# A change to a kernel

A Trainium2 kernel in Tile for eight cores. Each change is traced through the code before it is run; then its result is given, and at the end why.

## The inputs

From the reference program:

~~~python
kernel_name = 'mk_decoder_postln_d1_seqx_r4_4ea1a5'
~~~

The reference program's inputs, by name, type and shape, before any split over the cores:

~~~text
x: bfloat16 [4, 512, 512]
ctx_1024: bfloat16 [4, 512, 256]
L0_attn_Wq: bfloat16 [512, 1024]
L0_attn_Wk: bfloat16 [512, 1024]
L0_attn_Wv: bfloat16 [512, 2048]
L0_attn_Wg: bfloat16 [512, 2048]
L0_attn_Ws: bfloat16 [512, 1024]
L0_attn_Wo: bfloat16 [2048, 512]
L0_attn_g_norm_weight: bfloat16 [128]
L0_xattn_Wq: bfloat16 [128, 256]
L0_xattn_bq: bfloat16 [128]
L0_xattn_Wk: bfloat16 [128, 256]
L0_xattn_bk: bfloat16 [128]
L0_ffn_w_gate: bfloat16 [2048, 512]
L0_ffn_w_up: bfloat16 [2048, 512]
L0_ffn_w_down: bfloat16 [512, 2048]
~~~

## The kernel

This version passes the check below. Lines that stand in the diff are not repeated here, as marked.

~~~python
# ... lines 1 to 3 stand in the diff
from concourse import mybir
from concourse.libnrt import PhysicalAddress, get_dma_mask_from_physical
F32 = mybir.dt.float32
BF = mybir.dt.bfloat16
F16 = mybir.dt.float16
AF = mybir.ActivationFunctionType
ALU = mybir.AluOpType
AX = mybir.AxisListType
G8 = [list(range(8))]
PAIR = ("core_a", "core_b")
ALL = ("core_a", "core_b", "hbm")
LN_EPS = 1e-5
MAGIC = 1536.0
def input_shard_spec():
    return {
        "x": (PAIR, None, None),
        "ctx_1024": (PAIR, None, None),
        "L0_attn_Wq": (None, "hbm"),
        "L0_attn_Wk": (None, "hbm"),
        "L0_attn_Ws": (None, "hbm"),
        "L0_attn_Wv": (None, "hbm"),
        "L0_attn_Wg": (None, "hbm"),
        "L0_attn_Wo": ("hbm", None),
        "L0_ffn_w_down": (None, ALL),
    }
def _hadamard(n):
    h = np.ones((1, 1), np.float32)
    while h.shape[0] < n:
        h = np.block([[h, h], [h, -h]])
    return h
def kernel(tc, ins, outs):
    nc = tc.nc
# ... lines 36 to 55 stand in the diff
        tc.psum_pool(name="ps", bufs=1) as ps,
    ):
        def pmm(dt=F32, shape=(128, 512)):
            return ps.tile(list(shape), dt, tag="mm", bufs=3, name="mm")
        def pss():
            return ps.tile([128, 512], F32, tag="s", bufs=2, name="s")
# ... lines 62 to 157 stand in the diff
            nc.gpsimd.memset(Hk[c][:], 0.0)
# ... lines 159 to 183 stand in the diff
                    sl = slice(p * 128, (p + 1) * 128)
                    for cc in range(c):
                        nc.tensor.matmul(hp[:, sl], k_sb[:, cc, sl], E[:, cc, sl], start=cc == 0, stop=cc == c - 1)
                hpv = hp[:].rearrange("k (p m) -> k p m", p=4)
                nc.scalar.copy(Hk[c][0:64, :, 0:64], hpv[0:64, :, 0:64])
                nc.scalar.copy(Hk[c][64:128, :, 64:128], hpv[64:128, :, 64:128])
                for j in range(2):
                    hp = pmm()
                    for pp in range(2):
                        p = 2 * j + pp
                        for cc in range(c):
                            nc.tensor.matmul(hp[:, pp * 256:(pp + 1) * 256], E[:, cc, p * 128:(p + 1) * 128], v_sb[:, cc, p * 256:(p + 1) * 256], start=cc == 0, stop=cc == c - 1)
                    hpv = hp[:].rearrange("m (p v) -> m p v", p=2)
                    nc.scalar.copy(Hv[c][0:64, 2 * j:2 * j + 2, 0:128], hpv[0:64, :, 0:128])
                    nc.scalar.copy(Hv[c][64:128, 2 * j:2 * j + 2, 128:256], hpv[64:128, :, 128:256])
            okp = pac()
            for p in range(4):
                if c:
                    nc.tensor.matmul(okp[:, p * 128:(p + 1) * 128], qT[:, p, tsl], Hk[c][:, p, :], start=True, stop=False)
# ... lines 203 to 241 stand in the diff
                b0 = (p % 2) * 256
                if c:
# ... lines 244 to 278 stand in the diff
                for arm in tc.SwitchCoreId([mybir.EngineType.Pool], n=128):
# ... lines 280 to 290 stand in the diff
        def ffn_weights():
# ... lines 292 to 298 stand in the diff
            msg = sb.tile([128, 4], F32, name="msg")
            nc.vector.tensor_copy(msg[:], q_[:])
            msgs = sb.tile([128, 8, 4], F32, name="msgs")
            with tc.collective(replica_groups=G8, shared_outs=[msgs[:]], sems=1) as cc:
                (sem,) = cc.sems
                inc = cc.remote_dma_broadcast_einops(msgs[:], msg[:], remote_sem=sem, repeat="R p f -> S p R f")
                cc.wait_inc(sem, inc, acquire=[msgs[:]])
            mean = sb.tile([128, 4], F32, name="mean")
            nc.vector.tensor_reduce(mean[:], msgs[:].rearrange("p r f -> p f r"), axis=AX.X, op=ALU.add)
            mc = sb.tile([128, 4], F32, name="mc")
            nc.vector.tensor_scalar(mc[:], mean[:], 1.0 / (2048 * 512), 1e-5, op0=ALU.mult, op1=ALU.max)
            nc.vector.tensor_scalar(thr[:, 0:3], mc[:, 0:3], 0.5, None, op0=ALU.mult)
            nc.vector.tensor_scalar(thr[:, 3:6], mc[:, 0:3], -0.5, None, op0=ALU.mult)
            mine = wk.tile([128, 2, 1024], BF, name="mine", tag="b4", bufs=6)
# ... lines 313 to 321 stand in the diff
                    for h in range(2):
                        p_ = pmm(BF, (128, 4, 128))
                        for k in range(4):
                            nc.tensor.transpose(p_[:, k, :], tv[:, h, k, :], ident)
                        nc.vector.tensor_copy(mv[:, :, h, :], p_[:])
                else:
                    tv = tern[:].rearrange("p (k h i) -> p k h i", k=4, h=2)
                    for h in range(2):
                        p_ = pmm(BF, (128, 4, 128))
                        for k in range(4):
                            nc.tensor.transpose(p_[:, k, :], tv[:, k, h, :], ident)
                        nc.vector.tensor_copy(mined[:, h * 512:(h + 1) * 512].rearrange("p (k n) -> p k n", k=4), p_[:])
            for dst, src in ((every[:].rearrange("p r a b -> p r (a b)"), mine[:].rearrange("p a b -> p (a b)")), (everyd[:], mined[:])):
                with tc.collective(replica_groups=G8, shared_outs=[dst], sems=1) as cc:
                    (sem,) = cc.sems
                    inc = cc.remote_dma_broadcast_einops(dst, src, remote_sem=sem, repeat="R p f -> S p R f")
                    cc.wait_inc(sem, inc, acquire=[dst])
            sc = sb.tile([128, 4], F32, name="fsc")
            nc.vector.tensor_scalar(sc[:, 0:1], mc[:, 0:1], -0.5, None, op0=ALU.mult)
            nc.vector.scalar_tensor_tensor(sc[:, 1:2], mc[:, 0:1], 0.5 / (2048.0 ** 0.5), mc[:, 1:2], op0=ALU.mult, op1=ALU.mult)
            nc.vector.tensor_scalar(sc[:, 2:3], mc[:, 2:3], -1.0 / 128, None, op0=ALU.mult)
            return sc
        aT = sb.tile([128, 4, 512], BF, name="aT")
        def xattn_map():
            cT = wk.tile([128, 2, 512], BF, name="cT", tag="b2", bufs=8)
            for k in range(2):
                p_ = pmm(BF, (128, 4, 128))
                for c in range(4):
                    nc.tensor.transpose(p_[:, c, :], ctx_sb[:, c, k * 128:(k + 1) * 128], ident)
                nc.vector.tensor_copy(cT[:, k, :].rearrange("p (c n) -> p c n", c=4), p_[:])
            wT_ = sb.tile([128, 2, 2, 128], BF, name="xwT")
            p_ = pmm(BF, (128, 4, 128))
            for i in range(2):
                for k in range(2):
                    nc.tensor.transpose(p_[:, 2 * i + k, :], wqk[:, i, k * 128:(k + 1) * 128], ident)
            nc.vector.tensor_copy(wT_[:].rearrange("p i k d -> p (i k) d"), p_[:])
            hl = []
            for i in range(2):
# ... lines 360 to 369 stand in the diff
            (qh, ql), (kh, kl) = hl
            at = wk.tile([128, 4, 512], BF, name="at", tag="b4", bufs=6)
            for m in range(4):
                sl = slice(m * 128, (m + 1) * 128)
                e_ = pmm()
                nc.tensor.matmul(e_[:], qh[:, sl], kh[:], start=True, stop=False)
                nc.tensor.matmul(e_[:], qh[:, sl], kl[:], start=False, stop=False)
# ... lines 377 to 383 stand in the diff
                nc.vector.reciprocal(rc[:], sm[:])
                nc.vector.tensor_scalar(at[:, m, :], pe[:], rc[:], None, op0=ALU.mult)
            for k in range(4):
                p_ = pmm(BF, (128, 4, 128))
                for m in range(4):
                    nc.tensor.transpose(p_[:, m, :], at[:, m, k * 128:(k + 1) * 128], ident)
                nc.vector.tensor_copy(aT[:, k, :].rearrange("p (m n) -> p m n", m=4), p_[:])
        def layernorm(dst, src, nm):
            st = wk.tile([128, 6], F32, name="st")
            nc.vector.bn_stats(st[:], src)
            mv = wk.tile([128, 2], F32, name="mv")
            nc.vector.bn_aggr(mv[:], st[:])
            ve = wk.tile([128, 1], F32, name="ve")
            nc.vector.tensor_scalar(ve[:], mv[:, 1:2], LN_EPS, None, op0=ALU.add)
            rstd = wk.tile([128, 1], F32, name="rstd")
            nc.gpsimd.tensor_tensor(rstd[:], ve[:], mhalf[:, 0:1], op=ALU.pow)
            nc.vector.tensor_scalar(dst, src, mv[:, 0:1], rstd[:], op0=ALU.subtract, op1=ALU.mult)
        def transpose4(dst, src):
# ... lines 402 to 421 stand in the diff
            am = wk.tile([128, 1], F32, name="am")
            nc.vector.tensor_reduce(am[:], x2[:], axis=AX.X, op=ALU.max, apply_absolute_value=True)
            am2 = wk.tile([128, 1], F32, name="am2")
# ... lines 425 to 437 stand in the diff
            for j in range(4):
                ga, ua = pss(), pss()
                for a, dst in ((0, ga), (1, ua)):
# ... lines 441 to 449 stand in the diff
            for j in range(4):
# ... lines 451 to 465 stand in the diff
                for g in range(4):
                    nc.tensor.matmul(zs[j][:, g * 128:(g + 1) * 128], yT[:, 4 * j + g, :], HK, start=True, stop=True)
                nc.vector.tensor_reduce(za[:, j:j + 1], zs[j][:], axis=AX.X, op=ALU.max, apply_absolute_value=True)
            zm = wk.tile([128, 1], F32, name="zm")
            nc.vector.tensor_reduce(zm[:], za[:], axis=AX.X, op=ALU.max)
            zt = wk.tile([128, 1], F32, name="zt")
            nc.vector.tensor_scalar(zt[:], zm[:], fsc[:, 1:2], 1e-5, op0=ALU.mult, op1=ALU.max)
            zr = wk.tile([128, 1], F32, name="zr")
            nc.vector.reciprocal(zr[:], zt[:])
            zq = wk.tile([128, 1], F32, name="zq")
            nc.vector.tensor_scalar(zq[:], zr[:], fsc[:, 1:2], 128.0, op0=ALU.mult, op1=ALU.mult)
            dq = wk.tile([128, 1], F32, name="dq")
            nc.vector.tensor_scalar(dq[:], zt[:], fsc[:, 2:3], None, op0=ALU.mult)
# ... lines 479 to 488 stand in the diff
                for g in range(8):
                    nc.tensor.transpose(p_[:, g, :], z16[:, 8 * j + g, :], ident16[:])
                nc.vector.tensor_scalar(zT[:, 8 * j:8 * j + 8, :], p_[:], MAGIC, 127.0, op0=ALU.subtract, op1=ALU.min)
# ... lines 492 to 500 stand in the diff
                (sem,) = cc.sems
                inc = cc.remote_dma_broadcast_einops(allo[:], fin[:], remote_sem=sem, repeat="R p f -> S p R f")
                cc.wait_inc(sem, inc, acquire=[allo[:]])
            ov = out[:, :, :].rearrange("b (c hf q) d -> c q b hf d", c=4, hf=2)
# ... lines 505 to 517 stand in the diff
~~~

## The check

Each version is built for the chip and then run in the instruction-level simulator with its race detector on. The run must end, and the outputs must be finite and agree with the reference within bounds. A version can fail by a data race, a semaphore race, a deadlock, NaN or inf, wrong values, a read of memory that it has not written, or a refusal by the build. The simulator fills memory that was never written with NaN and refuses most reads of bytes that still belong to an earlier tile. Tile gives a tile its slot at its first write; tiles of one tag take their slots in the order in which the code first writes them, while other ready work may be reordered; a deadlock over slots is found when the kernel is built.

## Change 1, to the kernel above

~~~diff
--- before.py
+++ after.py
@@ -1,3 +1,4 @@
+import ml_dtypes
 import numpy as np
 import concourse.bass as bass
 import concourse.tile as tile
@@ -36,20 +37,25 @@
     out = outs[0]
     x, ctx = ins["x"], ins["ctx_1024"]
     eye = np.eye(128, dtype=np.float32)
-    swap = np.roll(eye, 64, axis=1)
     consts = np.concatenate(
         [
-            _hadamard(128),
-            np.kron(_hadamard(16), np.eye(8, dtype=np.float32)),
             eye,
             np.triu(np.ones((128, 128), np.float32)),
             np.ones((128, 128), np.float32),
+            _hadamard(128),
+            np.kron(_hadamard(16), np.eye(8, dtype=np.float32)),
         ],
         axis=1,
     )
-    perms = np.concatenate([np.concatenate([eye, swap], 1), np.concatenate([swap, eye], 1)], 0)
-    const_tab = nc.inline_tensor(consts, name="const_tab")
-    perm_tab = nc.inline_tensor(perms, name="perm_tab")
+    def perm_of(h):
+        p = np.roll(eye, 64 * h, axis=0)
+        own, oth = p[:, 0:64], p[:, 64:128]
+        z = np.zeros((128, 64), np.float32)
+        half = [np.concatenate(t, 1) * 0.5 for t in ((own, z), (z, own), (oth, z), (z, oth))]
+        return np.concatenate([p] + half, 1)
+    perms = np.concatenate([perm_of(0), perm_of(1)], 0)
+    const_tab = nc.inline_tensor(consts.astype(ml_dtypes.bfloat16), name="const_tab")
+    perm_tab = nc.inline_tensor(perms.astype(ml_dtypes.bfloat16), name="perm_tab")
     with (
         tc.sbuf_pool(name="sb", bufs=1) as sb,
         tc.sbuf_pool(name="wk", bufs=2) as wk,
@@ -62,96 +68,47 @@
         def pac():
             return ps.tile([128, 512], F32, tag="acc", bufs=3, name="acc")
         cst = sb.tile([128, 640], BF, name="cst")
-        nc.gpsimd.dma_start(out=cst[:], in_=const_tab[:, :])
-        H128, HK, ident, triu, ones = (cst[:, i * 128:(i + 1) * 128] for i in range(5))
-        x_sb = sb.tile([128, 4, 512], BF, name="x_sb")
-        for hf in range(2):
-            nc.sync.dma_start(out=x_sb[:, 2 * hf:2 * hf + 2, :], in_=x[0, 256 * hf:256 * hf + 256, :].rearrange("(c p) d -> p c d", p=128))
+        nc.sync.dma_start(out=cst[:], in_=const_tab[:, :])
+        ident, triu, ones, H128, HK = (cst[:, i * 128:(i + 1) * 128] for i in range(5))
         def load_w(name, n, eng):
             t = wk.tile([128, 4, n], BF, name="w_" + name, tag="b4" if n == 512 else "b8", bufs=6 if n == 512 else 2)
             eng.dma_start(out=t[:], in_=ins["L0_attn_" + name][:, :].rearrange("(k p) n -> p k n", p=128))
             return t
+        x_sb = sb.tile([128, 4, 512], BF, name="x_sb")
+        for hf in range(2):
+            nc.sync.dma_start(out=x_sb[:, 2 * hf:2 * hf + 2, :], in_=x[0, 256 * hf:256 * hf + 256, :].rearrange("(c p) d -> p c d", p=128))
         Ws = load_w("Ws", 512, nc.scalar)
+        Wk = load_w("Wk", 512, nc.sync)
         Wq = load_w("Wq", 512, nc.sync)
-        Wk = load_w("Wk", 512, nc.sync)
-        perm = sb.tile([128, 256], BF, name="perm")
-        pid = nc.gpsimd.partition_id()
-        hb = pid % 2
-        nc.gpsimd.dma_start(out=perm[:], in_=perm_tab[bass.ds(hb * 128, 128), :])
+        ctx_sb = wk.tile([128, 4, 256], BF, name="ctx_sb", tag="b2", bufs=8)
+        nc.gpsimd.dma_start(out=ctx_sb[:], in_=ctx[0, :, :].rearrange("(c p) d -> p c d", p=128))
+        wqk = sb.tile([128, 2, 256], BF, name="wqk")
+        nc.gpsimd.dma_start(out=wqk[:, 0, :], in_=ins["L0_xattn_Wq"][:, :])
+        nc.gpsimd.dma_start(out=wqk[:, 1, :], in_=ins["L0_xattn_Wk"][:, :])
         Wv = load_w("Wv", 1024, nc.sync)
-        Wg = load_w("Wg", 1024, nc.sync)
-        w3 = [wk.tile([128, 1024], BF, name="w3_%d" % i, tag="b2", bufs=8) for i in range(3)]
+        w3 = sb.tile([128, 3, 1024], BF, name="w3")
         pid_s = nc.sync.partition_id()
         for a, nm in enumerate(["L0_ffn_w_gate", "L0_ffn_w_up"]):
             rows = ins[nm][:, :].rearrange("(h s m l) d -> s m h l d", h=16, s=8, m=2)
             for m in range(2):
-                nc.sync.dma_start(out=w3[a][:, m * 512:(m + 1) * 512], in_=rows[bass.ds(pid_s, 1), m])
-        nc.sync.dma_start(out=w3[2][:].rearrange("p (h d) -> p h d", h=4), in_=ins["L0_ffn_w_down"][:, :].rearrange("(h p) d -> p h d", p=128))
+                nc.sync.dma_start(out=w3[:, a, m * 512:(m + 1) * 512], in_=rows[bass.ds(pid_s, 1), m])
+        nc.sync.dma_start(out=w3[:, 2, :].rearrange("p (h d) -> p h d", h=4), in_=ins["L0_ffn_w_down"][:, :].rearrange("(h p) d -> p h d", p=128))
+        Wg = load_w("Wg", 1024, nc.sync)
+        perm = sb.tile([128, 640], BF, name="perm")
+        nc.sync.dma_start(out=perm[:], in_=perm_tab[bass.ds((pid_s % 2) * 128, 128), :])
+        vecs_b = sb.tile([128, 4], BF, name="vecs_b")
+        for i, nm in enumerate(["L0_attn_g_norm_weight", "L0_xattn_bq", "L0_xattn_bk"]):
+            nc.gpsimd.dma_start(out=vecs_b[:, i:i + 1], in_=ins[nm][:].rearrange("(p o) -> p o", o=1))
         Wo = sb.tile([128, 8, 512], BF, name="w_o")
         nc.sync.dma_start(out=Wo[:], in_=ins["L0_attn_Wo"][:, :].rearrange("(h p) n -> p h n", p=128))
-        ctx_sb = wk.tile([128, 4, 256], BF, name="ctx_sb", tag="b2", bufs=8)
-        nc.sync.dma_start(out=ctx_sb[:], in_=ctx[0, :, :].rearrange("(c p) d -> p c d", p=128))
-        wqk = sb.tile([128, 2, 256], BF, name="wqk")
-        nc.sync.dma_start(out=wqk[:, 0, :], in_=ins["L0_xattn_Wq"][:, :])
-        nc.sync.dma_start(out=wqk[:, 1, :], in_=ins["L0_xattn_Wk"][:, :])
-        vecs_b = sb.tile([128, 4], BF, name="vecs_b")
-        for i, nm in enumerate(["L0_attn_g_norm_weight", "L0_xattn_bq", "L0_xattn_bk"]):
-            nc.sync.dma_start(out=vecs_b[:, i:i + 1], in_=ins[nm][:].rearrange("(p o) -> p o", o=1))
         vecs = sb.tile([128, 4], F32, name="vecs")
-        nc.vector.tensor_copy(vecs[:, 0:3], vecs_b[:, 0:3])
+        nc.gpsimd.tensor_copy(vecs[:, 0:3], vecs_b[:, 0:3])
         gwh = sb.tile([128, 1], F32, name="gwh")
-        nc.vector.tensor_scalar(gwh[:], vecs[:, 0:1], 0.5, None, op0=ALU.mult)
-        permh = sb.tile([128, 256], BF, name="permh")
-        nc.vector.tensor_scalar(permh[:], perm[:], 0.5, None, op0=ALU.mult)
+        nc.gpsimd.tensor_scalar(gwh[:], vecs[:, 0:1], 0.5, None, op0=ALU.mult)
         mhalf = sb.tile([128, 8], F32, name="mhalf")
         nc.gpsimd.memset(mhalf[:], -0.5)
         ones_f = sb.tile([128, 128], F32, name="ones_f")
         nc.gpsimd.memset(ones_f[:], 1.0)
-        xT = sb.tile([128, 4, 512], BF, name="xT")
-        for c in range(4):
-            p_ = pmm(BF, (128, 4, 128))
-            for k in range(4):
-                nc.tensor.transpose(p_[:, k, :], x_sb[:, c, k * 128:(k + 1) * 128], ident)
-            nc.vector.tensor_copy(xT[:, :, c * 128:(c + 1) * 128], p_[:])
-        def proj_T(W, p):
-            q_ = pmm()
-            for k in range(4):
-                nc.tensor.matmul(q_[:], W[:, k, p * 128:(p + 1) * 128], xT[:, k, :], start=k == 0, stop=k == 3)
-            return q_
-        ET = sb.tile([128, 4, 512], BF, name="ET")
-        for p in range(4):
-            q_ = proj_T(Ws, p)
-            sc = wk.tile([128, 512], F32, name="sc", tag="f2", bufs=6)
-            nc.vector.tensor_scalar(sc[:], q_[:], 32.0, -32.0, op0=ALU.min, op1=ALU.max)
-            nc.scalar.activation(ET[:, p, :], sc[:], AF.Exp)
-        E = sb.tile([128, 4, 512], BF, name="E")
-        for c in range(4):
-            p_ = pmm(BF, (128, 4, 128))
-            for p in range(4):
-                nc.tensor.transpose(p_[:, p, :], ET[:, p, c * 128:(c + 1) * 128], ident)
-            nc.vector.tensor_copy(E[:, c, :].rearrange("t (p m) -> t p m", p=4), p_[:])
-        R = sb.tile([128, 4, 512], F32, name="R")
-        for c in range(4):
-            q_ = pac()
-            for cc in range(c + 1):
-                nc.tensor.matmul(q_[:], ones if cc < c else triu, E[:, cc, :], start=cc == 0, stop=cc == c)
-            ln = wk.tile([128, 512], F32, name="ln", tag="f2", bufs=6)
-            nc.scalar.activation(ln[:], q_[:], AF.Ln)
-            nc.scalar.activation(R[:, c, :], ln[:], AF.Exp, scale=-1.0)
-        qT = sb.tile([128, 4, 512], BF, name="qT")
-        kT = sb.tile([128, 4, 512], BF, name="kT")
-        for p in range(4):
-            q_ = proj_T(Wq, p)
-            nc.scalar.mul(qT[:, p, :], q_[:], 0.125)
-            q_ = proj_T(Wk, p)
-            nc.vector.tensor_copy(kT[:, p, :], q_[:])
-        k_sb = sb.tile([128, 3, 512], BF, name="k_sb")
-        for c in range(3):
-            p_ = pmm(BF, (128, 4, 128))
-            for p in range(4):
-                nc.tensor.transpose(p_[:, p, :], kT[:, p, c * 128:(c + 1) * 128], ident)
-            nc.vector.tensor_copy(k_sb[:, c, :].rearrange("t (p m) -> t p m", p=4), p_[:])
-        v_sb = sb.tile([128, 4, 1024], BF, name="v_sb")
         Hk = [None] + [sb.tile([128, 4, 128], BF, name="Hk%d" % c) for c in range(1, 3)]
         Hv = [None] + [sb.tile([128, 4, 256], BF, name="Hv%d" % c) for c in range(1, 3)]
         for c in range(1, 3):
@@ -159,25 +116,81 @@
             nc.gpsimd.memset(Hv[c][:], 0.0)
         Hk.append(Hk[1])
         Hv.append(Hv[1])
-        ysend = sb.tile([128, 2, 512], BF, name="ysend")
-        yown = sb.tile([128, 2, 512], F32, name="yown")
+        ident16 = sb.tile([128, 128], F16, name="ident16")
+        nc.gpsimd.tensor_copy(ident16[:], ident)
+        xT = sb.tile([128, 4, 512], BF, name="xT")
+        ET = sb.tile([128, 4, 512], BF, name="ET")
+        E = sb.tile([128, 4, 512], BF, name="E")
+        R = sb.tile([128, 4, 512], F32, name="R")
+        qT = sb.tile([128, 4, 512], BF, name="qT")
+        kT = sb.tile([128, 4, 512], BF, name="kT")
+        k_sb = sb.tile([128, 3, 512], BF, name="k_sb")
+        v_sb = sb.tile([128, 4, 1024], BF, name="v_sb")
+        ysend = [sb.tile([128, 512], BF, name="ysend%d" % T) for T in range(2)]
         recv = [sb.tile([128, 512], BF, name="recv%d" % T) for T in range(2)]
-        def attn_chunk(c):
-            tsl = slice(c * 128, (c + 1) * 128)
+        e_hi, e_lo = float(np.exp(32.0)), float(np.exp(-32.0))
+        def proj_T(W, p):
+            q_ = pmm()
+            for k in range(4):
+                nc.tensor.matmul(q_[:], W[:, k, p * 128:(p + 1) * 128], xT[:, k, :], start=k == 0, stop=k == 3)
+            return q_
+        def load_xT():
+            for c in range(4):
+                p_ = pmm(BF, (128, 4, 128))
+                for k in range(4):
+                    nc.tensor.transpose(p_[:, k, :], x_sb[:, c, k * 128:(k + 1) * 128], ident)
+                nc.vector.tensor_copy(xT[:, :, c * 128:(c + 1) * 128], p_[:])
+        def s_proj():
+            for p in range(4):
+                q_ = proj_T(Ws, p)
+                sc = wk.tile([128, 512], BF, name="sc", tag="b1", bufs=7)
+                nc.scalar.activation(sc[:], q_[:], AF.Exp)
+                nc.vector.tensor_scalar(ET[:, p, :], sc[:], e_hi, e_lo, op0=ALU.min, op1=ALU.max)
+        def e_nat():
+            for c in range(4):
+                p_ = pmm(BF, (128, 4, 128))
+                for p in range(4):
+                    nc.tensor.transpose(p_[:, p, :], ET[:, p, c * 128:(c + 1) * 128], ident)
+                nc.vector.tensor_copy(E[:, c, :].rearrange("t (p m) -> t p m", p=4), p_[:])
+        def qk_proj(p):
+            q_ = proj_T(Wk, p)
+            nc.vector.tensor_copy(kT[:, p, :], q_[:])
+            q_ = proj_T(Wq, p)
+            nc.scalar.mul(qT[:, p, :], q_[:], 0.125)
+        def norms(c):
+            q_ = pac()
+            for cc in range(c + 1):
+                nc.tensor.matmul(q_[:], ones if cc < c else triu, E[:, cc, :], start=cc == 0, stop=cc == c)
+            ln = wk.tile([128, 512], F32, name="ln", tag="f2", bufs=5)
+            nc.scalar.activation(ln[:], q_[:], AF.Ln)
+            nc.scalar.activation(R[:, c, :], ln[:], AF.Exp, scale=-1.0)
+        def k_nat(c):
+            p_ = pmm(BF, (128, 4, 128))
+            for p in range(4):
+                nc.tensor.transpose(p_[:, p, :], kT[:, p, c * 128:(c + 1) * 128], ident)
+            nc.vector.tensor_copy(k_sb[:, c, :].rearrange("t (p m) -> t p m", p=4), p_[:])
+        def v_proj(c):
             for j in range(2):
                 q_ = pmm()
                 for k in range(4):
-                    nc.tensor.matmul(q_[:], xT[:, k, tsl], Wv[:, k, j * 512:(j + 1) * 512], start=k == 0, stop=k == 3)
+                    nc.tensor.matmul(q_[:], xT[:, k, c * 128:(c + 1) * 128], Wv[:, k, j * 512:(j + 1) * 512], start=k == 0, stop=k == 3)
                 nc.scalar.copy(v_sb[:, c, j * 512:(j + 1) * 512], q_[:])
-            S1 = wk.tile([128, 2, 4, 128], BF, name="S1", tag="b2", bufs=8)
+        tri_b = triu.unsqueeze(1).broadcast_to([128, 4, 128])
+        stt = [dict() for _ in range(4)]
+        def masked(dst, lhs, rhs):
             sA, sB = pss(), pss()
             for p in range(4):
                 for h, s_ in ((0, sA), (1, sB)):
-                    r = slice(64 * h, 64 * h + 64)
-                    nc.tensor.matmul(s_[:, p * 128:(p + 1) * 128], kT[r, p, tsl], qT[r, p, tsl], start=True, stop=True)
-            tri_b = triu.unsqueeze(1).broadcast_to([128, 4, 128])
-            for h, s_ in ((0, sA), (1, sB)):
-                nc.vector.tensor_tensor(S1[:, h], s_[:].rearrange("s (p t) -> s p t", p=4), tri_b, op=ALU.mult)
+                    nc.tensor.matmul(s_[:, p * 128:(p + 1) * 128], lhs(h, p), rhs(h, p), start=True, stop=True)
+            nc.vector.tensor_tensor(dst[:, 0], sA[:].rearrange("s (p t) -> s p t", p=4), tri_b, op=ALU.mult)
+            nc.scalar.copy(dst[:, 1], sB[:].rearrange("s (p t) -> s p t", p=4))
+            nc.gpsimd.affine_select(out=dst[:, 1], in_=dst[:, 1], pattern=[[0, 4], [1, 128]], compare_op=ALU.is_ge, fill=0.0, base=0, channel_multiplier=-1)
+        def att_A(c):
+            d = stt[c]
+            tsl = slice(c * 128, (c + 1) * 128)
+            rr = [slice(0, 64), slice(64, 128)]
+            S1 = wk.tile([128, 2, 4, 128], BF, name="S1", tag="b2", bufs=8)
+            masked(S1, lambda h, p: kT[rr[h], p, tsl], lambda h, p: qT[rr[h], p, tsl])
             if c:
                 hp = pmm()
                 for p in range(4):
@@ -203,39 +216,45 @@
                 for h in range(2):
                     msl = slice(p * 128 + h * 64, p * 128 + h * 64 + 64)
                     nc.tensor.matmul(okp[:, msl], S1[:, h, p, :], E[:, c, msl], start=(c == 0), stop=(c == 0 or h == 1))
-            okn = wk.tile([128, 8, 64], F32, name="okn", tag="f2", bufs=6)
-            nc.vector.tensor_tensor(okn[:].rearrange("t h m -> t (h m)"), okp[:], R[:, c, :], op=ALU.mult)
+            d["okp"] = okp
+        def att_B(c):
+            d = stt[c]
+            okn = wk.tile([128, 8, 64], F32, name="okn", tag="f2", bufs=5)
+            nc.vector.tensor_tensor(okn[:].rearrange("t h m -> t (h m)"), d["okp"][:], R[:, c, :], op=ALU.mult)
             mx = wk.tile([128, 8], F32, name="mx")
             nc.vector.tensor_reduce(mx[:], okn[:], axis=AX.X, op=ALU.max)
-            oks = wk.tile([128, 8, 64], F32, name="oks", tag="f2", bufs=6)
-            nc.vector.tensor_tensor(oks[:], okn[:], mx[:].unsqueeze(2).broadcast_to([128, 8, 64]), op=ALU.subtract)
-            e = wk.tile([128, 8, 64], F32, name="e", tag="f2", bufs=6)
-            nc.scalar.activation(e[:], oks[:], AF.Exp)
+            nc.gpsimd.tensor_tensor(okn[:], okn[:], mx[:].unsqueeze(2).broadcast_to([128, 8, 64]), op=ALU.subtract)
+            e = wk.tile([128, 8, 64], F32, name="e", tag="f2", bufs=5)
+            nc.scalar.activation(e[:], okn[:], AF.Exp)
+            w = wk.tile([128, 512], BF, name="w", tag="b1", bufs=7)
+            nc.gpsimd.tensor_tensor(w[:], e[:].rearrange("t h m -> t (h m)"), R[:, c, :], op=ALU.mult)
             ssum = wk.tile([128, 8], F32, name="ssum")
             nc.vector.tensor_reduce(ssum[:], e[:], axis=AX.X, op=ALU.add)
-            w = wk.tile([128, 512], BF, name="w", tag="b1", bufs=8)
-            nc.vector.tensor_tensor(w[:], e[:].rearrange("t h m -> t (h m)"), R[:, c, :], op=ALU.mult)
-            p_ = pmm(BF, (128, 4, 128))
-            for p in range(4):
-                nc.tensor.transpose(p_[:, p, :], w[:, p * 128:(p + 1) * 128], ident)
-            wT = wk.tile([128, 4, 128], BF, name="wT", tag="b1", bufs=8)
-            nc.scalar.copy(wT[:], p_[:])
-            S2 = wk.tile([128, 2, 4, 128], BF, name="S2", tag="b2", bufs=8)
-            sA, sB = pss(), pss()
-            for p in range(4):
-                for h, s_ in ((0, sA), (1, sB)):
-                    r = slice(64 * h, 64 * h + 64)
-                    nc.tensor.matmul(s_[:, p * 128:(p + 1) * 128], ET[r, p, tsl], wT[r, p, :], start=True, stop=True)
-            for h, s_ in ((0, sA), (1, sB)):
-                nc.vector.tensor_tensor(S2[:, h], s_[:].rearrange("s (p t) -> s p t", p=4), tri_b, op=ALU.mult)
+            ep = wk.tile([128, 8], F32, name="ep")
+            nc.vector.scalar_tensor_tensor(ep[:], ssum[:], LN_EPS, ssum[:], op0=ALU.mult, op1=ALU.mult)
+            d["ep"], d["w"] = ep, w
+        def att_G(c):
+            d = stt[c]
             sg = wk.tile([128, 1024], BF, name="sg", tag="b2", bufs=8)
             for j in range(2):
                 q_ = pmm()
                 for k in range(4):
-                    nc.tensor.matmul(q_[:], xT[:, k, tsl], Wg[:, k, j * 512:(j + 1) * 512], start=k == 0, stop=k == 3)
-                th = wk.tile([128, 512], F32, name="th", tag="f2", bufs=6)
+                    nc.tensor.matmul(q_[:], xT[:, k, c * 128:(c + 1) * 128], Wg[:, k, j * 512:(j + 1) * 512], start=k == 0, stop=k == 3)
+                th = wk.tile([128, 512], F32, name="th", tag="f2", bufs=5)
                 nc.scalar.activation(th[:], q_[:], AF.Tanh, scale=0.5)
                 nc.vector.scalar_tensor_tensor(sg[:, j * 512:(j + 1) * 512], th[:], 1.0, q_[:], op0=ALU.add, op1=ALU.mult)
+            d["sg"] = sg
+        def att_C(c):
+            d = stt[c]
+            tsl = slice(c * 128, (c + 1) * 128)
+            rr = [slice(0, 64), slice(64, 128)]
+            p_ = pmm(BF, (128, 4, 128))
+            for p in range(4):
+                nc.tensor.transpose(p_[:, p, :], d["w"][:, p * 128:(p + 1) * 128], ident)
+            wT = wk.tile([128, 4, 128], BF, name="wT", tag="b1", bufs=7)
+            nc.vector.tensor_copy(wT[:], p_[:])
+            S2 = wk.tile([128, 2, 4, 128], BF, name="S2", tag="b2", bufs=8)
+            masked(S2, lambda h, p: ET[rr[h], p, tsl], lambda h, p: wT[rr[h], p, :])
             op_ = [pac(), pac()]
             for p in range(4):
                 o_ = op_[p // 2]
@@ -244,35 +263,41 @@
                     nc.tensor.matmul(o_[:, b0:b0 + 256], wT[:, p, :], Hv[c][:, p, :], start=True, stop=False)
                 for h in range(2):
                     nc.tensor.matmul(o_[:, b0 + h * 128:b0 + h * 128 + 128], S2[:, h, p, :], v_sb[:, c, (2 * p + h) * 128:(2 * p + h + 1) * 128], start=(c == 0), stop=(c == 0 or h == 1))
+            d["o"] = op_
+        def att_D(c, oTT):
+            d = stt[c]
+            op_ = d["o"]
             ss = wk.tile([128, 8], F32, name="ss")
+            rs0 = wk.tile([128, 8], F32, name="rs0")
+            rs = wk.tile([128, 8], F32, name="rs")
+            og = wk.tile([128, 1024], BF, name="og", tag="b2", bufs=8)
+            p_ = pmm(BF, (128, 8, 128))
             for j in range(2):
-                sq = wk.tile([128, 4, 128], F32, name="sq", tag="f2", bufs=6)
+                hs = slice(4 * j, 4 * j + 4)
+                sq = wk.tile([128, 4, 128], F32, name="sq", tag="f2", bufs=5)
                 nc.scalar.activation(sq[:], op_[j][:].rearrange("t (h v) -> t h v", h=4), AF.Square)
-                nc.vector.tensor_reduce(ss[:, 4 * j:4 * j + 4], sq[:], axis=AX.X, op=ALU.add)
-            ep = wk.tile([128, 8], F32, name="ep")
-            nc.vector.scalar_tensor_tensor(ep[:], ssum[:], LN_EPS, ssum[:], op0=ALU.mult, op1=ALU.mult)
-            rs0 = wk.tile([128, 8], F32, name="rs0")
-            nc.vector.scalar_tensor_tensor(rs0[:], ss[:], 1.0 / 128, ep[:], op0=ALU.mult, op1=ALU.add)
-            rs = wk.tile([128, 8], F32, name="rs")
-            nc.gpsimd.tensor_tensor(rs[:], rs0[:], mhalf[:], op=ALU.pow)
-            og = wk.tile([128, 1024], BF, name="og", tag="b2", bufs=8)
+                nc.vector.tensor_reduce(ss[:, hs], sq[:], axis=AX.X, op=ALU.add)
+                nc.vector.scalar_tensor_tensor(rs0[:, hs], ss[:, hs], 1.0 / 128, d["ep"][:, hs], op0=ALU.mult, op1=ALU.add)
+                nc.gpsimd.tensor_tensor(rs[:, hs], rs0[:, hs], mhalf[:, hs], op=ALU.pow)
             for h in range(8):
-                nc.vector.scalar_tensor_tensor(og[:, h * 128:(h + 1) * 128], op_[h // 4][:, (h % 4) * 128:(h % 4) * 128 + 128], rs[:, h:h + 1], sg[:, h * 128:(h + 1) * 128], op0=ALU.mult, op1=ALU.mult)
-            pc = perm[:, (c % 2) * 128:(c % 2) * 128 + 128]
-            pch = permh[:, (c % 2) * 128:(c % 2) * 128 + 128]
-            oT = wk.tile([128, 8, 128], BF, name="oT", tag="b2", bufs=8)
-            p_ = pmm(BF, (128, 8, 128))
+                nc.vector.scalar_tensor_tensor(og[:, h * 128:(h + 1) * 128], op_[h // 4][:, (h % 4) * 128:(h % 4) * 128 + 128], rs[:, h:h + 1], d["sg"][:, h * 128:(h + 1) * 128], op0=ALU.mult, op1=ALU.mult)
             for h in range(8):
-                nc.tensor.transpose(p_[:, h, :], og[:, h * 128:(h + 1) * 128], pc)
-            nc.scalar.mul(oT[:], p_[:], gwh[:])
-            y_ = pac()
-            nc.tensor.matmul(y_[:], pch, x_sb[:, c, :], start=True, stop=False)
-            for h in range(8):
-                nc.tensor.matmul(y_[:], oT[:, h, :], Wo[:, h, :], start=False, stop=h == 7)
-            own = slice(0, 64) if c % 2 == 0 else slice(64, 128)
-            oth = slice(64, 128) if c % 2 == 0 else slice(0, 64)
-            nc.scalar.copy(ysend[oth, c // 2, :], y_[oth, :])
-            nc.vector.tensor_copy(yown[own, c // 2, :], y_[own, :])
+                nc.tensor.transpose(p_[:, h, :], og[:, h * 128:(h + 1) * 128], perm[:, 0:128])
+            i = c % 2
+            nc.vector.tensor_scalar(oTT[:, :, :, 64 * i:64 * i + 64], p_[:].rearrange("v h (s q) -> v s h q", s=2), gwh[:], None, op0=ALU.mult)
+        yps = [None, None]
+        def att_Y(T, oTT):
+            for s_ in (1, 0):
+                y_ = pac()
+                for i in range(2):
+                    b0 = 128 + 256 * s_ + 128 * i
+                    nc.tensor.matmul(y_[:], perm[:, b0:b0 + 128], x_sb[:, 2 * T + i, :], start=i == 0, stop=False)
+                for h in range(8):
+                    nc.tensor.matmul(y_[:], oTT[:, s_, h, :], Wo[:, h, :], start=False, stop=h == 7)
+                if s_:
+                    nc.scalar.copy(ysend[T][:], y_[:])
+                else:
+                    yps[T] = y_
         def exchange(T):
             with tc.collective(replica_groups=G8, shared_outs=[recv[T][:]], sems=1, alternate_barrier_sems=True) as cc:
                 (sem,) = cc.sems
@@ -280,11 +305,8 @@
                     me = int(arm)
                     peer = PhysicalAddress.from_phys(me ^ 1)
                     m = get_dma_mask_from_physical(me, me ^ 1)
-                    for i in range(2):
-                        src = slice(64, 128) if i == 0 else slice(0, 64)
-                        dst = slice(0, 64) if i == 0 else slice(64, 128)
-                        cc.remote_dma(recv[T][dst, :], ysend[src, T, :], remote_sem=sem, pid=peer.pnc, routing_id=peer.rid, dma_engine_mask=m)
-                cc.wait_inc(sem, 32, acquire=[recv[T][:]])
+                    cc.remote_dma(recv[T][:], ysend[T][:], remote_sem=sem, pid=peer.pnc, routing_id=peer.rid, dma_engine_mask=m)
+                cc.wait_inc(sem, 16, acquire=[recv[T][:]])
         every = sb.tile([128, 8, 2, 1024], BF, name="every")
         everyd = sb.tile([128, 8, 1024], BF, name="everyd")
         thr = sb.tile([128, 8], F32, name="thr")
@@ -292,7 +314,7 @@
             part = sb.tile([128, 4], F32, name="part")
             for i in range(3):
                 junk = wk.tile([128, 1024], BF, name="junk", tag="b2", bufs=8)
-                nc.scalar.activation(junk[:], w3[i][:], AF.Abs, accum_out=part[:, i:i + 1])
+                nc.scalar.activation(junk[:], w3[:, i, :], AF.Abs, accum_out=part[:, i:i + 1])
             nc.gpsimd.memset(part[:, 3:4], 0.0)
             q_ = pmm(F32, (128, 4))
             nc.tensor.matmul(q_[:], ones_f[:], part[:], start=True, stop=True)
@@ -313,9 +335,9 @@
             mined = wk.tile([128, 1024], BF, name="mined", tag="b2", bufs=8)
             for i in range(3):
                 gt = wk.tile([128, 1024], BF, name="gt", tag="b2", bufs=8)
-                nc.vector.tensor_scalar(gt[:], w3[i][:], thr[:, i:i + 1], None, op0=ALU.is_gt)
+                nc.vector.tensor_scalar(gt[:], w3[:, i, :], thr[:, i:i + 1], None, op0=ALU.is_gt)
                 tern = wk.tile([128, 1024], BF, name="tern", tag="b2", bufs=8)
-                nc.vector.scalar_tensor_tensor(tern[:], w3[i][:], thr[:, 3 + i:4 + i], gt[:], op0=ALU.is_lt, op1=ALU.subtract)
+                nc.vector.scalar_tensor_tensor(tern[:], w3[:, i, :], thr[:, 3 + i:4 + i], gt[:], op0=ALU.is_lt, op1=ALU.subtract)
                 if i < 2:
                     tv = tern[:].rearrange("p (h k d) -> p h k d", h=2, k=4)
                     mv = mine[:, i, :].rearrange("p (k h n) -> p k h n", k=4, h=2)
@@ -360,10 +382,10 @@
                 q_ = pmm()
                 for k in range(2):
                     nc.tensor.matmul(q_[:], wT_[:, i, k, :], cT[:, k, :], start=k == 0, stop=k == 1)
-                f_ = wk.tile([128, 512], F32, name="xf", tag="f2", bufs=6)
+                f_ = wk.tile([128, 512], F32, name="xf", tag="f2", bufs=5)
                 nc.vector.tensor_scalar(f_[:], q_[:], vecs[:, 1 + i:2 + i], None, op0=ALU.add)
-                hi = wk.tile([128, 512], BF, name="xhi%d" % i, tag="b1", bufs=8)
-                lo = wk.tile([128, 512], BF, name="xlo%d" % i, tag="b1", bufs=8)
+                hi = wk.tile([128, 512], BF, name="xhi%d" % i, tag="b1", bufs=7)
+                lo = wk.tile([128, 512], BF, name="xlo%d" % i, tag="b1", bufs=7)
                 nc.vector.tensor_copy(hi[:], f_[:])
                 nc.vector.tensor_tensor(lo[:], f_[:], hi[:], op=ALU.subtract)
                 hl.append((hi, lo))
@@ -377,7 +399,7 @@
                 nc.tensor.matmul(e_[:], ql[:, sl], kh[:], start=False, stop=True)
                 nm = wk.tile([128, 1], F32, name="nm")
                 nc.vector.tensor_reduce(nm[:], e_[:], axis=AX.X, op=ALU.max, negate=True)
-                pe = wk.tile([128, 512], F32, name="pe", tag="f2", bufs=6)
+                pe = wk.tile([128, 512], F32, name="pe", tag="f2", bufs=5)
                 sm = wk.tile([128, 1], F32, name="sm")
                 nc.scalar.activation(pe[:], e_[:], AF.Exp, bias=nm[:], accum_out=sm[:])
                 rc = wk.tile([128, 1], F32, name="rc")
@@ -402,20 +424,20 @@
             p_ = pmm(BF, (128, 4, 128))
             for k in range(4):
                 nc.tensor.transpose(p_[:, k, :], src[:, k * 128:(k + 1) * 128], ident)
-            nc.scalar.copy(dst[:], p_[:])
+            nc.vector.tensor_copy(dst[:], p_[:])
         def tail(T, fsc):
-            r1 = wk.tile([128, 512], F32, name="r1", tag="f2", bufs=6)
-            nc.vector.tensor_tensor(r1[:], yown[:, T, :], recv[T][:], op=ALU.add)
+            r1 = wk.tile([128, 512], F32, name="r1", tag="f2", bufs=5)
+            nc.vector.tensor_tensor(r1[:], yps[T][:], recv[T][:], op=ALU.add)
             x1 = wk.tile([128, 512], F32, name="x1")
             layernorm(x1[:], r1[:], "a")
-            x1b = wk.tile([128, 512], BF, name="x1b", tag="b1", bufs=8)
+            x1b = wk.tile([128, 512], BF, name="x1b", tag="b1", bufs=7)
             nc.vector.tensor_copy(x1b[:], x1[:])
-            x1T = wk.tile([128, 4, 128], BF, name="x1T", tag="b1", bufs=8)
+            x1T = wk.tile([128, 4, 128], BF, name="x1T", tag="b1", bufs=7)
             transpose4(x1T, x1b)
             q_ = pmm()
             for k in range(4):
                 nc.tensor.matmul(q_[:], x1T[:, k, :], aT[:, k, :], start=k == 0, stop=k == 3)
-            r2 = wk.tile([128, 512], F32, name="r2", tag="f2", bufs=6)
+            r2 = wk.tile([128, 512], F32, name="r2", tag="f2", bufs=5)
             nc.vector.tensor_tensor(r2[:], q_[:], x1[:], op=ALU.add)
             x2 = wk.tile([128, 512], F32, name="x2")
             layernorm(x2[:], r2[:], "b")
@@ -425,13 +447,13 @@
             nc.vector.tensor_scalar(am2[:], am[:], 1e-5, 1.0 / 128, op0=ALU.max, op1=ALU.mult)
             scl = wk.tile([128, 1], F32, name="scl")
             nc.vector.reciprocal(scl[:], am2[:])
-            qf = wk.tile([128, 512], F32, name="qf", tag="f2", bufs=6)
+            qf = wk.tile([128, 512], F32, name="qf", tag="f2", bufs=5)
             nc.vector.tensor_scalar(qf[:], x2[:], scl[:], 127.0, op0=ALU.mult, op1=ALU.min)
-            qh = wk.tile([128, 512], F16, name="qh", tag="b1", bufs=8)
+            qh = wk.tile([128, 512], F16, name="qh", tag="b1", bufs=7)
             nc.vector.tensor_scalar(qh[:], qf[:], MAGIC, None, op0=ALU.add)
-            xd = wk.tile([128, 512], BF, name="xd", tag="b1", bufs=8)
+            xd = wk.tile([128, 512], BF, name="xd", tag="b1", bufs=7)
             nc.vector.tensor_scalar(xd[:], qh[:], MAGIC, am2[:], op0=ALU.subtract, op1=ALU.mult)
-            xdT = wk.tile([128, 4, 128], BF, name="xdT", tag="b1", bufs=8)
+            xdT = wk.tile([128, 4, 128], BF, name="xdT", tag="b1", bufs=7)
             transpose4(xdT, xd)
             inter = wk.tile([128, 16, 128], BF, name="inter", tag="b4", bufs=6)
             ev = every[:].rearrange("p r a (k m n) -> p r a k m n", k=4, m=2)
@@ -441,9 +463,9 @@
                     for mm in range(4):
                         for k in range(4):
                             nc.tensor.matmul(dst[:, mm * 128:(mm + 1) * 128], ev[:, 2 * j + mm // 2, a, k, mm % 2, :], xdT[:, k, :], start=k == 0, stop=k == 3)
-                tg = wk.tile([128, 512], F32, name="tg", tag="f2", bufs=6)
+                tg = wk.tile([128, 512], F32, name="tg", tag="f2", bufs=5)
                 nc.scalar.activation(tg[:], ga[:], AF.Tanh, scale=fsc[:, 0:1])
-                sl_ = wk.tile([128, 512], F32, name="sl_", tag="f2", bufs=6)
+                sl_ = wk.tile([128, 512], F32, name="sl_", tag="f2", bufs=5)
                 nc.vector.scalar_tensor_tensor(sl_[:], tg[:], 1.0, ga[:], op0=ALU.add, op1=ALU.mult)
                 nc.vector.tensor_tensor(inter[:, 4 * j:4 * j + 4, :].rearrange("p m t -> p (m t)"), sl_[:], ua[:], op=ALU.mult)
             y_sb = wk.tile([128, 16, 16, 8], BF, name="y_sb", tag="b4", bufs=6)
@@ -451,15 +473,13 @@
                 q_ = pmm()
                 for mm in range(4):
                     nc.tensor.matmul(q_[:, mm * 128:(mm + 1) * 128], inter[:, 4 * j + mm, :], H128, start=True, stop=True)
-                src = q_[:].rearrange("t (m h l) -> t m h l", m=4, h=16)
-                for mm in range(4):
-                    (nc.scalar.copy if mm % 2 else nc.vector.tensor_copy)(y_sb[:, :, 4 * j + mm, :], src[:, mm])
+                nc.scalar.copy(y_sb[:, :, 4 * j:4 * j + 4, :], q_[:].rearrange("t (m h l) -> t h m l", m=4, h=16))
             yT = wk.tile([128, 16, 128], BF, name="yT", tag="b4", bufs=6)
             for j in range(2):
                 p_ = pmm(BF, (128, 8, 128))
                 for g in range(8):
                     nc.tensor.transpose(p_[:, g, :], y_sb[:, 8 * j + g].rearrange("t m l -> t (m l)"), ident)
-                nc.scalar.copy(yT[:, 8 * j:8 * j + 8, :], p_[:])
+                nc.vector.tensor_copy(yT[:, 8 * j:8 * j + 8, :], p_[:])
             zs = [pac(), pac(), pac(), pss()]
             za = wk.tile([128, 4], F32, name="za")
             for j in range(4):
@@ -479,10 +499,7 @@
             z16 = wk.tile([128, 16, 128], F16, name="z16", tag="b4", bufs=6)
             for j in range(4):
                 d_ = z16[:, 4 * j:4 * j + 4, :].rearrange("p g f -> p (g f)")
-                if j % 2 == 0:
-                    nc.vector.tensor_scalar(d_, zs[j][:], zq[:], MAGIC, op0=ALU.mult, op1=ALU.add)
-                else:
-                    nc.scalar.activation(d_, zs[j][:], AF.Copy, bias=MAGIC, scale=zq[:])
+                nc.scalar.activation(d_, zs[j][:], AF.Copy, bias=MAGIC, scale=zq[:])
             zT = wk.tile([128, 16, 128], BF, name="zT", tag="b4", bufs=6)
             for j in range(2):
                 p_ = pmm(F16, (128, 8, 128))
@@ -492,9 +509,9 @@
             d_ = pmm()
             for g in range(16):
                 nc.tensor.matmul(d_[:], zT[:, g, :], everyd[:, g // 2, (g % 2) * 512:(g % 2) * 512 + 512], start=g == 0, stop=g == 15)
-            r3 = wk.tile([128, 512], F32, name="r3", tag="f2", bufs=6)
+            r3 = wk.tile([128, 512], F32, name="r3", tag="f2", bufs=5)
             nc.vector.scalar_tensor_tensor(r3[:], d_[:], dq[:], x2[:], op0=ALU.mult, op1=ALU.add)
-            fin = wk.tile([128, 512], BF, name="fin", tag="b1", bufs=8)
+            fin = wk.tile([128, 512], BF, name="fin", tag="b1", bufs=7)
             layernorm(fin[:], r3[:], "c")
             allo = wk.tile([128, 8, 512], BF, name="allo%d" % T, tag="b8", bufs=2)
             with tc.collective(replica_groups=G8, shared_outs=[allo[:]], sems=1) as cc:
@@ -505,13 +522,52 @@
             for i in range(2):
                 for hf in range(2):
                     (nc.sync if hf else nc.scalar).dma_start(out=ov[2 * T + i, :, :, hf, :], in_=allo[64 * i:64 * i + 64, :, :].rearrange("q (b hf) d -> q b hf d", hf=2)[:, :, hf, :])
-        ident16 = sb.tile([128, 128], F16, name="ident16")
-        nc.vector.tensor_copy(ident16[:], ident)
+        def new_oTT(T):
+            return wk.tile([128, 2, 8, 128], BF, name="oTT%d" % T, tag="b4", bufs=6)
+        oTT = [None, None]
+        load_xT()
+        s_proj()
+        qk_proj(0)
+        qk_proj(1)
+        e_nat()
+        qk_proj(2)
+        qk_proj(3)
+        for c in range(4):
+            norms(c)
+        v_proj(0)
+        att_A(0)
+        k_nat(0)
+        att_B(0)
+        v_proj(1)
+        att_A(1)
+        att_G(0)
+        k_nat(1)
+        att_B(1)
+        att_C(0)
+        v_proj(2)
+        att_A(2)
+        att_G(1)
+        oTT[0] = new_oTT(0)
+        att_D(0, oTT[0])
         xattn_map()
+        att_C(1)
+        k_nat(2)
+        att_B(2)
         fsc = ffn_weights()
-        for T in range(2):
-            attn_chunk(2 * T)
-            attn_chunk(2 * T + 1)
-            exchange(T)
-        for T in range(2):
-            tail(T, fsc)
+        v_proj(3)
+        att_A(3)
+        att_D(1, oTT[0])
+        att_Y(0, oTT[0])
+        exchange(0)
+        att_G(2)
+        att_C(2)
+        att_B(3)
+        att_G(3)
+        oTT[1] = new_oTT(1)
+        att_D(2, oTT[1])
+        att_C(3)
+        att_D(3, oTT[1])
+        att_Y(1, oTT[1])
+        exchange(1)
+        tail(0, fsc)
+        tail(1, fsc)
~~~

### Trace

1. Hunks in order.
 - Hunk 1: `import ml_dtypes`.
 - Hunk 2: `consts` reordered and both tables stored as bfloat16; `perm_tab` is now 256 by 640.
 - Hunk 3: `cst` loads on sync and loads are reordered. `w3` becomes one `sb` tile [128, 3, 1024], `perm` is [128, 640], `permh` is gone, and `vecs`/`gwh` move to gpsimd.
 - Hunks 3 and 4: `attn_chunk` is split into `att_A`, `att_B`, `att_G`, `att_C`, `att_D`, `att_Y`; `masked` uses `affine_select`; `sc` moves to tag "b1".
 - Later hunks: f2 goes from 6 to 5 slots and b1 from 8 to 7. `ysend` is two tiles, `yown` is gone, and `yps[T]` stays in PSUM tag "acc". The exchange does one send and waits for 16.
 - Tail: r1 reads `yps[T][:]`; evacuations change engine.
 - Last hunk: interleaved call order; `oTT` in tag "b4".

2. Constants. The new column order is eye, triu, ones, H128, HK, and the unpack `ident, triu, ones, H128, HK` has the same order. Five blocks of 128 give 640 columns, the shape of `cst`. The entries are 0, 1, -1 and 0.5, exact in bfloat16. Both tables are now bfloat16, so no DMA on sync casts; the Trainium skill ties casting DMAs to GpSimd, and that need is gone.

3. `perm_of(h)` gives 128 + 4·128 = 640 columns. `att_Y` uses b0 = 128 + 256·s_ + 128·i: s_=0 gives 128 and 256, s_=1 gives 384 and 512. These are (own, z), (z, own), (oth, z), (z, oth), all in bounds. The result has chunk 2T's half in rows 0..63 and chunk 2T+1's half in rows 64..127. `att_D` writes oTT at 64·i for the same i, so the layouts agree. The peer's "oth" rows are this core's own rows in the same positions, so a whole-tile send matches.

4. Semaphore of the exchange. The old loop sent twice and waited for 32; one send now matches `cc.wait_inc(sem, 16, ...)`. `ysend[T]` is written by `nc.scalar.copy(ysend[T][:], y_[:])` before `exchange(T)`. The count agrees.

5. SBUF space, per partition, since the total is large. The `sb` pool:
 - cst 1280, x_sb 4096, w3 6144, Wo 8192, perm 1280, wqk 1024: 22016.
 - ones_f 512, Hk 2048, Hv 4096, ident16 256: 28928.
 - xT, ET, E 12288; R 8192; qT and kT 8192; k_sb 3072; v_sb 8192: 68864.
 - ysend 2048, recv 2048, every 32768, everyd 16384, aT 4096, xwT 1024: 127232.

 The `wk` pool: b4 24576, b8 16384, b2 16384, f2 10240, b1 7168, x1 and x2 8192: 82944. The sum is 210176. Small tiles padded to 32 bytes are about 450 in `sb` and about 1400 in `wk`, giving roughly 212030 against about 212800 (about 208 KiB). Against the passing code: w3 adds 6144 and perm 256, while yown removes 4096, f2 2048 and b1 1024, a net of 768 bytes less. It fits.

6. Engine legality. `affine_select` on gpsimd works on `dst[:, 1]`, which is SBUF; the gpsimd subtract on `okn` and multiply into `w` read SBUF only. ScalarE and VectorE take the PSUM reads. `r1` has one PSUM input, `yps[T]`, and one SBUF input, `recv[T]`, within the one-PSUM-input rule for VectorE. The mask keeps t - s >= 0, the same as triu. These are legal.

7. PSUM tag "acc", three slots, is the place where lifetimes grew. First-write order is: norms 0..3; okp0; okp1; o0 twice; okp2; o1 twice; okp3; Y(0) send, Y(0) own; o2 twice; o3 twice; Y(1) send, Y(1) own; tail(0) zs[0..2]; tail(1) zs[0..2]. The early trips: o0, o0', okp2 fill three slots, then `att_D(0)` frees two for o1. `att_B(2)` frees okp2 for okp3, and `att_D(1)` frees two for Y(0).

8. Does `att_C(2)` stall? After `att_Y(0)`, okp3 and yps[0] are held and one slot is free. op_[1] of chunk 2 needs okp3 released, and its reader is in `att_B(3)`, later in the code. That reader writes `okn` (f2), whose predecessors in f2 are the `th` tiles of `att_G(2)`. Those depend on mm slots, xT and Wg, and not on op_[1]. `att_B(3)`'s multiply can therefore be scheduled ahead and free okp3. No cycle here.

9. Later trips: `att_D(2)` frees o2 for o3, with yps[0] still held. `att_D(3)` frees o3, then Y(1) send and Y(1) own take two slots. The send tile is freed by the scalar copy. Entering the tails, yps[0] and yps[1] are held.

10. Tail(0): `nc.vector.tensor_tensor(r1[:], yps[T][:], recv[T][:], op=ALU.add)` frees yps[0]. yps[1] is read only by the same line in `tail(1, fsc)`. Then `zs = [pac(), pac(), pac(), pss()]` asks for three acc slots with yps[1] in one of them. zs[0] and zs[1] take the two free slots. Can they be recycled for zs[2]? Their last reader is the `z16` activation with `scale=zq[:]`. zq comes from zt, from zm, from all four columns of `za`, including `za[:, 2:3]`, the reduce over zs[2]. They cannot, so zs[2] needs yps[1] released.

11. Can tail(1)'s r1 run early, as `att_B(3)` could in step 8? Its inputs yps[1] and recv[1] do not depend on tail(0). But r1 carries `tag="f2", bufs=5`. The f2 order in tail(0) is r1, r2, qf, four pairs tg/sl_, then r3; only after r3 comes r1 of tail(1). Tiles of one tag are first written in code order, so r1(1) follows the first write of r3(0). That write is `nc.vector.scalar_tensor_tensor(r3[:], d_[:], dq[:], x2[:], ...)`, which needs d_, from zT, from z16, from zq, from zs[2].

12. The cycle is closed: zs[2] of tail(0) waits for the slot of yps[1]; that slot waits for r1(1); r1(1) waits in f2 behind r3(0); r3(0) waits for zs[2]. More free f2 slots do not help, since the order is what binds. The old code read y_ into `yown` inside each chunk, so no acc tile lived across a tail; that evacuation is the removed block.

13. Remaining places. b4: oTT[0] and oTT[1] sit among Ws, Wk, Wq, at and mine with six slots, and their readers precede later users. b1: the four xhi/xlo tiles plus two `w` tiles fit in seven.

14. Weighing: values, semaphores, space and operand rules came out clean where printed. The slot cycle holds on every schedule that respects tag order, and it would be met while the kernel is built, before any simulation. The forecast is a deadlock over the "acc" and "f2" slots.

Verdict before the run: it deadlocks (chance of passing: 4 in 100).

### Result

The version deadlocked.

~~~text
concourse.bass_interp.DeadlockException: Deadlock detected!
Tile acc_1729 (needed by I-1742, InstMatmult from kernel.py::487) is waiting for a slot of tag 'acc' (without tag= or offset=, a tile's tag is its name) of pool 'ps' (bufs=3); all of that tag's slots are held by acc_1324, acc_1727, acc_1728.
If the tiles on a line above must be live at the same time, raise bufs= for their tag or give some of them another tag.
Core 0, ins I-1743, InstMatmult from kernel.py::487 deadlocked waiting for instruction I-1742, InstMatmult from kernel.py::487 to start in instruction I-1743
Core 0, ins I-1744, InstMatmult from kernel.py::487 deadlocked waiting for instruction I-1742, InstMatmult from kernel.py::487 to start in instruction I-1744
Core 0, ins I-1746, InstTensorReduce from kernel.py::488 deadlocked waiting for instruction I-1743, InstMatmult from kernel.py::487 to complete in instruction I-1746
Core 0, ins I-1746, InstTensorReduce from kernel.py::488 deadlocked waiting for instruction I-1745, InstMatmult from kernel.py::487 to complete in instruction I-1746
Core 0, ins I-1746, InstTensorReduce from kernel.py::488 deadlocked waiting for instruction I-1744, Inst
~~~

## Trying a fix

Steps 10 to 12 found it: `acc_1729` is `zs[2]` of `tail(0, fsc)`, `acc_1727` and `acc_1728` are `zs[0]` and `zs[1]`, and `acc_1324` is `yps[1]`. A repair must need only two "acc" slots there; tag "s" has its second slot idle.

~~~diff
--- before.py
+++ after.py
@@ -481,5 +481,5 @@
                     nc.tensor.transpose(p_[:, g, :], y_sb[:, 8 * j + g].rearrange("t m l -> t (m l)"), ident)
                 nc.vector.tensor_copy(yT[:, 8 * j:8 * j + 8, :], p_[:])
-            zs = [pac(), pac(), pac(), pss()]
+            zs = [pac(), pac(), pss(), pss()]
             za = wk.tile([128, 4], F32, name="za")
             for j in range(4):
~~~

With `yps[1]` held, `zs[0]` and `zs[1]` fill the other two "acc" slots, and `zs[2]` and `zs[3]` fill the two "s" slots. Their earlier holders, `ga` and `ua`, are last read by the `inter` product, which needs no `zs`, and the `z16` reads free them before `tail(1, fsc)`. Both tiles keep their shape, so no space is added. The remaining risk is a fault of values or ordering that the build stop hid. Chance of passing: 85 in 100.

The patched version passed the check.

The run confirms that this one line cures the fault; the patched version was not run on a chip. `ga` and `ua` of `tail(1, fsc)` now both take slots that `z16` reads free, but they came after those reads anyway: they depend on r1 of tail(1), which waits in f2 behind r3 of tail(0), and r3 needs every `z16` read. "A repair must need only two" is too strong, since r1 of tail(1) could be hoisted instead, though that was not run. "last read by the `inter` product" is true of `ua`; `ga` is last read by `sl_`.

## Why change 1 failed

The deciding rule comes from the stated check: tiles of one tag are first written in the order in which the code writes them. It keeps r1 of tail(1) behind r3 of tail(0), so `yps[1]` cannot leave its slot early. Before the change, `nc.vector.tensor_copy(yown[own, c // 2, :], y_[own, :])` moved the own half to SBUF within its chunk, which protected the three slots that `zs` asks for.

On a chip. The build stops while the instructions are being ordered, so no program exists and nothing reaches a chip.

The trace in hindsight. Steps 10 and 11 decided it. Step 1 has harmless slips of place. It lists the two `ysend` tiles, the removed `yown` tile and the new slot counts under "Later hunks", though the `ysend` and `yown` declarations and the first `bufs=5` and `bufs=7` stand in hunk 4. It also places the split in "Hunks 3 and 4". `att_A` and `masked` stand in hunk 4, `att_B`, `att_G` and `att_C` in hunk 5, `att_D` and `att_Y` in hunk 6, so it is hunks 4 to 6. The recounted SBUF sum, 210176 bytes plus small tiles, stands. The doubt of step 8 about `att_C(2)` did not stop the build. The patched version keeps the printed pool sizes and passes, which settles the narrow space margin.

To carry over. When a change keeps a PSUM result in its slot instead of copying it out, count that tag's live tiles up to the last read. Then check whether the reader can really move ahead, since the tag of the reader's own output may order it behind the tile that is waiting.
